# A change to a kernel

A Trainium2 kernel in raw Bass. Each change is traced through the code before it is run; then its result is given, and at the end why.

## The inputs

From the reference program:

~~~python
kernel_name = 'mk_flamingo_gated_d2_seqx_r4_0aa5ad'
~~~

The reference program's inputs, by name, type and shape:

~~~text
x: float32 [16, 128, 256]
ctx_1024: float32 [16, 128, 256]
mask_BxS2_bf0: bool [16, 128]
mask_BxSxS2_ik0: int32 [16, 128, 128]
g_xattn: float32 [2]
g_ffn: float32 [2]
L0_xattn_Wq: float32 [256, 256]
L0_xattn_bq: float32 [256]
L0_xattn_Wk: float32 [256, 256]
L0_xattn_bk: float32 [256]
L0_xattn_Wv: float32 [256, 256]
L0_xattn_bv: float32 [256]
L0_ffn_router_w1: float32 [256, 128]
L0_ffn_router_w2: float32 [128, 16]
L0_ffn_w1: float32 [16, 256, 512]
L0_ffn_w2: float32 [16, 256, 512]
L0_ffn_w3: float32 [16, 512, 256]
L1_xattn_w_q: float32 [256, 256]
L1_xattn_w_k: float32 [256, 256]
L1_xattn_w_v: float32 [256, 256]
L1_xattn_w_o: float32 [256, 256]
L1_xattn_b_o: float32 [256]
L1_ffn_router_w: float32 [256, 32]
L1_ffn_w_gate: float32 [32, 256, 192]
L1_ffn_w_up: float32 [32, 256, 192]
L1_ffn_w_down: float32 [32, 192, 256]
L1_ffn_sh_gate: float32 [256, 512]
L1_ffn_sh_up: float32 [256, 512]
L1_ffn_sh_down: float32 [512, 256]
L1_ffn_sh_gate_w: float32 [256, 1]
~~~

## The kernel

This version passes the check below. Parts that the changes do not touch are left out, as marked.

~~~python
import concourse.bass as bass
from concourse import mybir
from contextlib import ExitStack
ACT = mybir.ActivationFunctionType
ALU = mybir.AluOpType
AX_X = mybir.AxisListType.X
F32 = mybir.dt.float32
BF16 = mybir.dt.bfloat16
F32R = mybir.dt.float32r
I32 = mybir.dt.int32
U8 = mybir.dt.uint8
U32 = mybir.dt.uint32
B, S, D = 16, 128, 256
# ... lines 14 to 26 left out
class Resident:
    def __init__(self, nc, ctx):
        def sb(name, shape, dt=F32):
            return ctx.enter_context(nc.sbuf_tensor(name, shape, dt))
        self.X = sb("X", [128, B, D])
        self.ident = sb("ident", [128, 128])
# ... lines 33 to 43 left out
        self.banks = [ctx.enter_context(nc.psum_tensor(f"bank{i}", [128, 512], F32)) for i in range(8)]
# ... lines 45 to 78 left out
def attention0_phase(nc, r, a, rows, shares, w_raw, raw_in, xtok, xn_dram, x_dram):
# ... lines 80 to 86 left out
    S_BANKS, PT_BANKS, OT = r.banks[0:4], r.banks[4:6], r.banks[7]
    KV, LOW, HIGH = r.banks[6], r.banks[6][:, 0:D], r.banks[6][:, D:2 * D]
# ... lines 89 to 91 left out
    UNIT_BANKS = (r.banks[0], r.banks[1], r.banks[2], r.banks[3], r.banks[6], r.banks[5])
# ... lines 93 to 96 left out
    with ExitStack() as ctx:
        def sb(name, shape, dt=F32):
            return ctx.enter_context(nc.sbuf_tensor("b0_" + name, shape, dt))
        def sem(name):
            return ctx.enter_context(nc.semaphore("b0_" + name))
# ... lines 102 to 117 left out
        P = [sb(f"P{n}", [128, NJ, NG, S]) for n in range(2)]
# ... lines 119 to 129 left out
        hid = P[0][:, :, :, :].rearrange("p j g s -> p (j g s)")
# ... lines 131 to 143 left out
        XK, HID, LOGITS = (r.banks[0:2], r.banks[2:4]), (r.banks[6], r.banks[5]), (r.banks[7], r.banks[4])
        TURNED = r.banks[0:2]
# ... lines 146 to 225 left out
        def _(pool):
# ... lines 227 to 256 left out
            for t in (r.ident, r.ident_bf):
                nc.gpsimd.memset(t[:, :], 0.0).then_inc(zeroed, 1)
            pool.wait_ge(zeroed, 2)
            for t in (r.ident, r.ident_bf):
# ... lines 261 to 269 left out
            nc.gpsimd.tensor_copy(own_cols[:, :, :].rearrange("p o (j n) -> p o j n", j=STRIPS),
                                  r.ident[:, :].rearrange("p (j o n) -> p o j n", j=STRIPS, o=2)).then_inc(own_made, 1)
# ... lines 272 to 303 left out
        def _(pe):
            def rows_and_queries(t):
                if t >= -2:
                    pe.wait_ge(v_sb, t + 3)
                if t + 3 < B:
                    pe.wait_ge(xb_sb, t + 4)
                    for k in range(KD):
                        last = nc.tensor.transpose(LOW[:, k * S:(k + 1) * S], xb[(t + 3) % 2][:, k * 128:(k + 1) * 128],
                                                   r.ident[:, :])
# ... lines 313 to 345 left out
            def turn_p(b, j):
# ... lines 347 to 352 left out
                for g in range(NG):
                    last = nc.tensor.transpose(pt_bank(b, j + 1)[:, g * S:(g + 1) * S], P[b % 2][:, j, g, :], r.ident[:, :])
# ... lines 355 to 365 left out
            def turn_back(b):
                pe.wait_ge(osT_sb, b + 1)
                pe.wait_ge(pt_sb, NJ * b + 3)
                for j in range(NJ):
                    last = nc.tensor.transpose(pt_bank(b + 1, 0)[:, j * S:(j + 1) * S], osT[:, j, :], r.ident[:, :])
                last.then_inc(o_ps, 1)
            def turn_group(g):
# ... lines 373 to 378 left out
                for k in range(KD):
                    for n in range(NB):
                        last = nc.tensor.transpose(XK[g % 2][k][:, n * S:(n + 1) * S],
                                                   XN[:, g * NB + n, k * 128:(k + 1) * 128], r.ident[:, :])
# ... lines 383 to 394 left out
            def logits(g):
# ... lines 396 to 398 left out
                for n in range(NB):
                    b = g * NB + n
                    at_col = PAD - (b % HB) * E0
                    last = nc.tensor.matmul(LOGITS[b // HB][:, 0:S], w2[:, at_col:at_col + 128], hid[:, b * S:(b + 1) * S],
# ... lines 403 to 464 left out
            nc.tensor.transpose(TURNED[0][:, 0:128], atf[:, :, :].rearrange("p h c -> p (h c)"), r.ident[:, :]
# ... lines 466 to 469 left out
            nc.tensor.transpose(TURNED[1][:, 0:128], share[:, :, :].rearrange("p h c -> p (h c)"), r.ident[:, :]
                                ).then_inc(turned_ps, 1)
        @block.scalar
        def _(act):
# ... lines 474 to 484 left out
            def take_p(b, j):
# ... lines 486 to 488 left out
                nc.scalar.copy(pT[j % 2][:, :, :].rearrange("p g s -> p (g s)"), pt_bank(b, j + 1)[:, :]).then_inc(pt_sb, 1)
            def take_sums(b):
# ... lines 491 to 493 left out
                nc.scalar.copy(osT[:, :, :].rearrange("p j s -> p (j s)"), OT[:, :]).then_inc(osT_sb, 1)
# ... lines 495 to 500 left out
            for whole, parts in ((wkv, wkv_parts), (wq, wq_parts)):
                nc.scalar.copy(parts[0][:, :, :], whole[:, :, :]).then_inc(w_hi, 1)
# ... lines 503 to 507 left out
            def take_group(g):
                act.wait_ge(xt_ps, g + 1)
                nc.scalar.copy(rT[:, 1, g * NB * S:(g + 1) * NB * S], XK[g % 2][1][:, :]).then_inc(xt1_sb, 1)
            def silu(g):
                act.wait_ge(h_ps, g + 1)
                nc.scalar.activation(hid[:, g * NB * S:(g + 1) * NB * S], HID[g % 2][:, :], ACT.Silu).then_inc(h_sb, 1)
            def take_unit(u):
                act.wait_ge(unit_ps, u + 1)
                if u < NKEYS:
                    g, half = u // 2, u % 2
                    nc.scalar.copy(r.kT[:, half, g * CG:(g + 1) * CG, :].rearrange("p b s -> p (b s)"), unit_bank(u)[:, :]
                                   ).then_inc(unit_sb, 1)
                else:
# ... lines 521 to 523 left out
                    nc.scalar.copy(r.V[:, n:n + 2, :].rearrange("p b d -> p (b d)"), unit_bank(u)[:, :]).then_inc(unit_sb, 1)
# ... lines 525 to 768 left out
class Attention1Inputs:
# ... lines 770 to 772 left out
    def __init__(self, nc, ctx):
        def sb(name, shape, dt=F32):
            return ctx.enter_context(nc.sbuf_tensor("b1_" + name, shape, dt))
# ... lines 776 to 799 left out
def attention1_phase(nc, r, a, early, w_raw, shared_in, x_dram, wgu, wgu_in):
    NJ, NG, NC, HP = STRIPS, 4, early.NC, 32
    S_BANKS, PT_BANKS, OT = r.banks[0:4], r.banks[4:6], r.banks[7]
    LOW, HIGH = r.banks[6][:, 0:D], r.banks[6][:, D:2 * D]
# ... lines 804 to 815 left out
    with ExitStack() as ctx:
        def sb(name, shape, dt=F32):
            return ctx.enter_context(nc.sbuf_tensor("b1_" + name, shape, dt))
        def sem(name):
            return ctx.enter_context(nc.semaphore("b1_" + name))
# ... lines 821 to 829 left out
        P = [late[:, n * NJ * NG * S:(n + 1) * NJ * NG * S].rearrange("p (j g s) -> p j g s", j=NJ, g=NG) for n in range(2)]
# ... lines 831 to 901 left out
        def _(pe):
            def next_values(u):
                for n in range(2):
                    b = 2 * u + n
                    for k in range(KD):
                        first = (b % 4 * KD + k) * S
                        last = nc.tensor.matmul(r.banks[u][:, n * D:(n + 1) * D], w_raw[b // 4][:, first:first + S], wv[:, k, :],
                                                start=k == 0, stop=k == KD - 1)
                last.then_inc(unit_ps, 1)
            def turn_rows(t):
# ... lines 912 to 922 left out
                for out, x in rows:
                    for k in range(KD):
                        last = nc.tensor.transpose(out[:, k * S:(k + 1) * S], x[:, k * 128:(k + 1) * 128], r.ident[:, :])
# ... lines 926 to 956 left out
            def turn_p(b, j):
# ... lines 958 to 963 left out
                for g in range(NG):
                    last = nc.tensor.transpose(pt_bank(b, TURN_USE[j])[:, g * S:(g + 1) * S], P[b % 2][:, j, g, :], r.ident[:, :])
# ... lines 966 to 979 left out
            def turn_back(b):
                pe.wait_ge(osT_sb, b + 1)
                pe.wait_ge(pt3_sb, b + 1)
                for j in range(NJ):
                    last = nc.tensor.transpose(pt_bank(b + 1, BACK_USE)[:, j * S:(j + 1) * S], osT[:, j, :], r.ident[:, :])
# ... lines 985 to 1024 left out
        def _(act):
# ... lines 1026 to 1031 left out
            def take_p(b, j):
# ... lines 1033 to 1035 left out
                nc.scalar.copy(pT[j % 2][:, :, :].rearrange("p g s -> p (g s)"), pt_bank(b, TURN_USE[j])[:, :]).then_inc(pt_sb, 1)
# ... lines 1037 to 1039 left out
            def take_values(u):
                act.wait_ge(unit_ps, u + 1)
                n = EARLY_V + 2 * u
                nc.scalar.copy(r.V[:, n:n + 2, :].rearrange("p b d -> p (b d)"), r.banks[u][:, :]).then_inc(unit_sb, 1)
# ... lines 1044 to 1065 left out
        def _(dve):
# ... lines 1067 to 1074 left out
            def take_turned(t):
                dve.wait_ge(turned_ps, t + 4)
                part = slice(0 if t + 3 < B else 1, 2 if t >= 1 else 1)
                nc.vector.tensor_copy(turned[t % 2][:, part, :, :].rearrange("p o k s -> p (o k s)"),
                                      r.banks[6][:, part.start * D:part.stop * D]).then_inc(turned_sb, 1)
# ... lines 1080 to 1170 left out
def experts0_phase(nc, r, a, rows, shares, w_raw, raw_in, xtok, xn_dram, x_dram, early):
    NH, NQ, NF = 2, 8, 2 * KF0
    SLOTS = 4 * 128
# ... lines 1174 to 1176 left out
    with ExitStack() as ctx:
        def sb(name, shape, dt=F32):
            return ctx.enter_context(nc.sbuf_tensor("e0_" + name, shape, dt))
        def sem(name):
            return ctx.enter_context(nc.semaphore("e0_" + name))
# ... lines 1182 to 1186 left out
        hid = [sb(f"hid{n}", [128, SLOTS]) for n in range(2)]
# ... lines 1188 to 1194 left out
        XK, G_BANK, U_BANK, EO = r.banks[0:2], r.banks[2:4], r.banks[4:6], r.banks[6:8]
# ... lines 1196 to 1230 left out
        def _(pe):
            def turn_over(e, h):
                pe.wait_ge(tok_in[h], e * 64 + 64)
                pe.wait_ge(xg_sb, e * 2 * NH + 2 * h + A_XG)
                for k in range(KD):
                    for n in range(4):
                        last = nc.tensor.transpose(XK[k][:, n * 128:(n + 1) * 128], xtok[h * 4 + n][:, k * 128:(k + 1) * 128],
                                                   r.ident[:, :])
# ... lines 1239 to 1283 left out
        def _(act):
            for s, ahead in ((sg_sb, A_SG), (hid_sb, A_HID), (y_sb, A_Y), (xg_sb, A_XG), (eo_ps, A_EO)):
                act.sem_inc(s, ahead)
            def split_weights(e, v, n, more=True):
# ... lines 1288 to 1290 left out
                nc.scalar.copy(w_parts[v][n][0][:, :], w_raw[n][:, :]).then_inc(w_hi, 1)
            def split_tokens(e, v, h):
                act.wait_ge(xt_ps, e * NH + h + 1)
                for k in range(KD):
                    nc.scalar.copy(xg[v][0][:, k, h * SLOTS:(h + 1) * SLOTS], XK[k][:, :]).then_inc(xg_hi, 1)
            def turn(i, first_turn, last_turn):
                for v in range(2):
                    e = i * 2 + v
                    more = not (last_turn and v == 1)
                    for f in range(NF):
# ... lines 1301 to 1304 left out
                        nc.scalar.copy(hidden[0][:, f, :], hid[f % 2][:, :]).then_inc(hi_sb, 1)
# ... lines 1306 to 1327 left out
        def _(dve):
# ... lines 1329 to 1338 left out
            def turn(i, first_turn, last_turn):
                for v in range(2):
                    e = i * 2 + v
                    more = not (last_turn and v == 1)
                    for f in range(NF):
# ... lines 1344 to 1348 left out
                        nc.vector.tensor_tensor(hid[f % 2][:, :], sg[f % 2][:, :], U_BANK[f % 2][:, :], ALU.mult
                                                ).then_inc(hid_sb, 1)
                        dve.wait_ge(hi_sb, n + 1)
                        nc.vector.tensor_tensor(hidden[1][:, f, :], hid[f % 2][:, :], hidden[0][:, f, :].bitcast(F32),
# ... lines 1353 to 1366 left out
FT = F1 // 3
KFS = FS // 128
TT, PT = 64, 128
PAIRS = -(-(B * S * TOPK + E1 * (TT - 1)) // PT)
def routing1_phase(nc, r, a, pair, w_raw, spare, shared_in, wgu, wgu_in, w4, tile_expert, tile_rows, tile_dest, xn_dram, xt, x_in):
# ... lines 1372 to 1374 left out
    with ExitStack() as ctx:
        def sb(name, shape, dt=F32):
            return ctx.enter_context(nc.sbuf_tensor("d1_" + name, shape, dt))
        def sem(name):
            return ctx.enter_context(nc.semaphore("d1_" + name))
# ... lines 1380 to 1393 left out
        ex, expert, member, totals, mine, before = (
            table_bf[:, 2 * n * B * E1:2 * (n + 1) * B * E1].bitcast(F32).rearrange("p (b e) -> p b e", b=B) for n in range(6))
# ... lines 1396 to 1407 left out
        earlier = sb("earlier", [128, 128], BF16)
# ... lines 1409 to 1422 left out
        places = sb("places", [128, PT])
# ... lines 1424 to 1441 left out
        XK, LOG = (r.banks[0:2], r.banks[2:4]), r.banks[4:8]
        G_BANK, U_BANK, Y = r.banks[0:2], r.banks[2:4], r.banks[6:8]
        BEFORE, TOTALS = r.banks[4], r.banks[5]
        MAP, TE = r.banks[4], r.banks[5]
# ... lines 1446 to 1458 left out
        def _(pool):
# ... lines 1460 to 1464 left out
            iota(places[:, :], [[1, PT]])
# ... lines 1466 to 1504 left out
        def _(pe):
            def turn_over(t):
# ... lines 1507 to 1510 left out
                for k in range(KD):
                    for n in range(NB):
                        last = nc.tensor.transpose(XK[t % 2][k][:, n * S:(n + 1) * S], xn[t][:, n, k * 128:(k + 1) * 128],
                                                   r.ident[:, :])
# ... lines 1515 to 1532 left out
            def down(i, between=None):
                pe.wait_ge(hid_sb, (i + 1) * KFS)
                for n in range(NB):
                    if i > 0 and n % 2 == 0:
                        pe.wait_ge(y_sb, (i - 1) * NB + n + 2)
                    for f in range(KFS):
                        last = nc.tensor.matmul(Y[n // 2][:, n % 2 * D:(n % 2 + 1) * D], hidden[i % 2][:, f, n * S:(n + 1) * S], wd[:, f, :],
# ... lines 1540 to 1575 left out
            def name_experts(f):
                if f == 0:
                    pe.wait_ge(te_sb, 1)
                    for u in range(2):
                        last = nc.tensor.matmul(TE[0:1, u * 128:(u + 1) * 128], te[:, u:u + 1], r.ident[:, :], start=True, stop=True)
# ... lines 1581 to 1591 left out
        def _(act):
            for t in range(NT):
                act.wait_ge(xt_ps, t + 1)
                nc.scalar.copy(xT[:, 1, t * NB * S:(t + 1) * NB * S], XK[t % 2][1][:, :]).then_inc(xt1_sb, 1)
# ... lines 1596 to 1598 left out
            for m in range(NT * KFS):
# ... lines 1600 to 1604 left out
                nc.scalar.copy(us[m % 2][:, :], U_BANK[m % 2][:, :]).then_inc(us_sb, 1)
        @block.vector
        def _(dve):
# ... lines 1608 to 1611 left out
            def added(i):
                for n in range(NB):
# ... lines 1614 to 1616 left out
                    nc.vector.scalar_tensor_tensor(out=r.X[:, b, :], in0=Y[n // 2][:, n % 2 * D:(n % 2 + 1) * D],
# ... lines 1618 to 1628 left out
            def mark_tile(n):
# ... lines 1630 to 1641 left out
                if n % 2 == 0:
                    nc.vector.tensor_tensor(
                        at_place[n % NMAP], places[:, :].rearrange("p (o n) -> p o n", o=1).broadcast_to((128, UNITS, PT)),
                        place_of[:, :, :].rearrange("p b (k o) -> p (b k) o", o=1)[:, part, :].broadcast_to((128, UNITS, PT)), ALU.is_equal
# ... lines 1646 to 1694 left out
            ch.link(nc.vector.tensor_copy(totals[:, :, :].rearrange("p b e -> p (b e)"), TOTALS[:, :]))
            for b in range(B):
                ch.link(nc.vector.tensor_tensor(upto[:, b + 1, :], upto[:, b, :], totals[:, b, :], ALU.add))
            ch.link(nc.vector.tensor_scalar(whole[:, :], upto[:, B, :], float(TT - 1), None, ALU.add))
            ch.link(nc.vector.tensor_scalar(tiled[:, :], whole[:, :], TT.bit_length() - 1, None, ALU.logical_shift_right))
            ch.link(nc.vector.tensor_copy(ntiles[:, :], tiled[:, :]))
            ch.link(nc.vector.tensor_tensor_scan(ends[:, :], ntiles[:, :], zeros[:, :], 0.0, ALU.add, ALU.add))
            for u in range(2):
                last = nc.vector.tensor_scalar(done[:, u, :], ends[:, :], tile_at[:, u:u + 1], None, ALU.is_le)
            ch.link(last)
            ch.link(nc.vector.tensor_reduce(te[:, :], done[:, :, :], AX_X, ALU.add))
            nc.vector.tensor_scalar(te[:, :], te[:, :], float(E1 - 1), None, ALU.min).then_inc(te_sb, 1)
            ch.link(nc.vector.tensor_tensor(first[:, :], ends[:, :], ntiles[:, :], ALU.subtract))
            ch.link(nc.vector.tensor_scalar(first[:, :], first[:, :], float(TT), None, ALU.mult))
            ch.link(nc.vector.tensor_tensor(before[:, :, :], before[:, :, :], upto[:, 0:B, :], ALU.add))
            ch.link(nc.vector.tensor_tensor(before[:, :, :], before[:, :, :],
                                            first[:, :].rearrange("p (o e) -> p o e", o=1).broadcast_to((128, B, E1)), ALU.add))
            for k in range(TOPK):
                ch.link(nc.vector.tensor_tensor(mine[:, :, :], choice[k][:, :, :], before[:, :, :], ALU.mult))
                ch.link(nc.vector.tensor_reduce(slotf[:, :, k], mine[:, :, :], AX_X, ALU.add))
            ch.link(nc.vector.tensor_copy(slot[:, :, :], slotf[:, :, :]))
            nc.vector.tensor_scalar(parts[0][:, :, :], slot[:, :, :], PT.bit_length() - 1, None, ALU.logical_shift_right)
            ch.link(nc.vector.tensor_scalar(parts[1][:, :, :], slot[:, :, :], PT - 1, None, ALU.bitwise_and))
            nc.vector.tensor_copy(tile_of[:, :, :], parts[0][:, :, :])
            nc.vector.tensor_copy(place_of[:, :, :], parts[1][:, :, :]).then_inc(parts_sb, 1)
            added(0)
            dve.wait_ge(parts_sb, 1)
            for n in range(2):
                mark_tile(n)
            dve.wait_ge(te_ps, 1)
            nc.vector.tensor_copy(tile_expert[:, :, :], TE[0:1, 0:256].rearrange("p (u n) -> p u n", u=2)[:, :, 0:PAIRS])
            mark_tile(2)
            gated(2, 0, 2)
            mark_tile(3)
            mark_tile(4)
            gated(2, 2, KFS)
            mark_tile(5)
            mark_tile(6)
            added(1)
            mark_tile(7)
            gated(3, 0, 3)
            dve.wait_ge(map_ps, ROUNDS)
            nc.vector.tensor_scalar(empty, MAP[:, PAIRS:2 * PAIRS], 0.0, 2.0 ** 20, ALU.is_equal, ALU.mult)
            ch.link(nc.vector.tensor_scalar(found, MAP[:, 0:PAIRS], float(TOPK * B), -1.0, ALU.mult, ALU.add))
            ch.link(nc.vector.tensor_tensor(found, found, MAP[:, PAIRS:2 * PAIRS], ALU.add))
            ch.link(nc.vector.tensor_tensor(tile_dest[:, :], found, empty, ALU.add))
            ch.link(nc.vector.tensor_scalar(clipped[:, :], tile_dest[:, :], TOPK.bit_length() - 1, B * S - 1,
                                            ALU.logical_shift_right, ALU.bitwise_and))
            nc.vector.tensor_copy(tile_rows[:, :], clipped[:, :]).then_inc(rows_sb, 1)
            gated(3, 3, KFS)
            added(2)
            added(3)
def experts1_phase(nc, r, a, pair, w_raw, spare, w4, tile_expert, tile_rows, tile_dest, xn_dram, ys_dram, wgu, wgu_in, xt, x_in, out):
    NBUF, NDOWN = 3, 6
    NXT = len(x_in)
    HALVES = (slice(0, FT), slice(FT, 2 * FT))
    with ExitStack() as ctx:
        def sb(name, shape, dt=F32):
            return ctx.enter_context(nc.sbuf_tensor("e1_" + name, shape, dt))
        def sem(name):
            return ctx.enter_context(nc.semaphore("e1_" + name))
        wt = [[w_raw[v][:, 0:KD * 2 * F1], sb(f"wt{v}_1", [128, KD * 2 * F1])] for v in range(NBUF)]
        NY = 4
        picked = [spare[:, :, :].rearrange("p (u k) d -> p u k d", u=2)]
        idle = [r.kT[:, :, :, :].rearrange("p o b s -> p (o b s)"), r.V[:, :, :].rearrange("p b d -> p (b d)")]
        whole = 2 * TOPK * D
        picked += [t[:, n * whole:(n + 1) * whole].rearrange("p (u k d) -> p u k d", u=2, k=TOPK)
                   for t, n in ((idle[0], 0), (idle[0], 1), (idle[1], 0))]
        rest = idle[1][:, whole:2 * whole]
        wd = [[[p[rows, u, 0:3, :] for u in range(2)] for rows in HALVES] for p in picked[1:NDOWN // 2 + 1]]
        xT = [sb(f"xT{v}", [128, KD, PT]) for v in range(2)]
        sg = [sb(f"sg{v}", [PT, F1]) for v in range(2)]
        hid = [sb(f"hid{v}", [PT, 3, 2, FT]) for v in range(2)]
        hidT = sb("hidT", [2 * FT, 3, PT])
        yt = [t[:, KD * 2 * F1:] for t in w_raw] + [rest[:, v * D:(v + 1) * D] for v in range(4, 8)] + [sb("yt", [128, D])]
        y_out = [sem(f"y_out{v}") for v in range(NXT)]
        wd_in = [sem(f"wd_in{v}") for v in range(NDOWN)]
        xt_ps, xt_sb, wt0_sb, wt1_sb, gu_ps, sg_sb, hid_sb, ht_ps, ht_sb, y_ps, y_sb = (sem(n) for n in (
            "xt_ps", "xt_sb", "wt0_sb", "wt1_sb", "gu_ps", "sg_sb", "hid_sb", "ht_ps", "ht_sb", "y_ps", "y_sb"))
        diag = [sb(f"diag{n}", [128, TOPK, 128]) for n in range(2)]
# ... lines 1775 to 1781 stand in the diff
        @block.sync
        def _(sp):
            def load_down(t):
                for u in range(2):
                    e = sp.value_load(tile_expert[0:1, u, t:t + 1], min_val=0, max_val=E1 - 1)
                    sp.dma_start(wd[t % NDOWN // 2][t % 2][u].rearrange("p c n -> p (c n)"),
                                 a["L1_down"][bass.ds(e, 1), :, :].rearrange("o p n -> p (o n)")).then_inc(wd_in[t % NDOWN], 16)
            for t in range(NDOWN):
                load_down(t)
            for t in range(PAIRS - NDOWN):
                sp.wait_ge(y_ps, t + 1)
                load_down(t + NDOWN)
            for v in range(NXT):
                sp.wait_ge(y_out[v], 16 * len(range(v, PAIRS, NXT)))
            rows = ys_dram.rearrange("(s n u k) d -> s n (u k d)", n=B // 2, u=2, k=TOPK)
            def load_pair(n):
                sp.dma_start(picked[n % NY][:, :, :, :].rearrange("p u k d -> p (u k d)"), rows[:, n, :]).then_inc(p_in[n % NY], 16)
            for n in range(NY):
                load_pair(n)
            for n in range(B // 2):
                sp.wait_ge(even_sb, n + 1)
                if n + NY < B // 2:
                    sp.wait_ge(odd_ps, n + 1)
                    load_pair(n + NY)
                sp.dma_start(out[2 * n, :, :], r.X[:, 2 * n, :]).then_inc(even_out, 16)
            sp.wait_ge(even_out, 16 * B // 2)
        @block.gpsimd
        def _(pool):
            def gather(t):
                pool.wait_ge(xt_ps, t - NXT + 1)
                nc.gpsimd.indirect_dma_start(
                    out=xt[t % NXT][:, :], out_offset=None, in_=xn_dram[:, :],
                    in_offset=bass.IndirectOffsetOnAxis(ap=tile_rows[:, t:t + 1], axis=0)).then_inc(x_in[t % NXT], 16)
            def scatter(t):
                pool.wait_ge(y_sb, t + 1)
                nc.gpsimd.indirect_dma_start(
                    out=ys_dram[:, :], out_offset=bass.IndirectOffsetOnAxis(ap=tile_dest[:, t:t + 1], axis=0),
                    in_=yt[t % NXT][:, :], in_offset=None, bounds_check=TOPK * B * S - 1, oob_is_err=False
                    ).then_inc(y_out[t % NXT], 16)
            for t in range(0, PAIRS, 2):
                for u in (t, t + 1):
                    if u + NXT < PAIRS:
                        gather(u + NXT)
                for u in (t, t + 1):
                    scatter(u)
        @block.tensor
        def _(pe):
            def turn_over(t):
                pe.wait_ge(x_in[t % NXT], (t // NXT + 1) * 16)
                for k in range(KD):
                    last = nc.tensor.transpose(XT[t % 2][:, k * PT:(k + 1) * PT], xt[t % NXT][:, k * 128:(k + 1) * 128],
                                               r.ident[:, :])
                last.then_inc(xt_ps, 1)
            def up(t):
                pe.wait_ge(wt0_sb, t + 1)
                pe.wait_ge(wt1_sb, t + 1)
                pe.wait_ge(xt_sb, t + 1)
                if t >= 2:
                    pe.wait_ge(hid_sb, t - 1)
                for k in range(KD):
                    for u in range(2):
                        last = nc.tensor.matmul(GU[t % 2][half(u), 0:2 * F1], xT[t % 2][:, k, half(u)],
                                                wt[t % NBUF][u][:, k * 2 * F1:(k + 1) * 2 * F1], start=k == 0, stop=k == KD - 1)
                last.then_inc(gu_ps, 1)
# ... lines 1846 to 1861 stand in the diff
                                                    wd[t % NDOWN // 2][s][u][:, c, :], start=c == 0, stop=c == 2)
                        if c == 2:
                            last.then_inc(y_ps, 1)
            for t in (0, 1):
                turn_over(t)
            for t in (0, 1):
                up(t)
            for t in (2, 3):
                turn_over(t)
            for t in range(0, PAIRS, 2):
                if t + 2 < PAIRS:
                    up(t + 2)
                    up(t + 3)
                turn_hidden(t)
                if t + 4 < PAIRS:
                    turn_over(t + 4)
                    turn_over(t + 5)
                down(t)
            pe.wait_ge(xt_sb, PAIRS)
            for n in range(B // 2):
                pe.wait_ge(p_in[n % NY], (n // NY + 1) * 16)
                pe.wait_ge(diag_sb, n + 1)
                if n >= 2:
                    pe.wait_ge(odd_sb, n - 1)
                nc.tensor.matmul(XT[n % 2][:, 0:D], r.ident[:, :], r.X[:, 2 * n + 1, :], start=True, stop=False)
                for k in range(TOPK):
                    last = nc.tensor.matmul(XT[n % 2][:, 0:D], diag[n % 2][:, k, :], picked[n % NY][:, 1, k, :],
                                            start=False, stop=k == TOPK - 1)
                last.then_inc(odd_ps, 1)
        @block.scalar
        def _(act):
            def take_weights(t):
                e = act.value_load(tile_expert[0:1, 0, t:t + 1], min_val=0, max_val=E1 - 1)
                nc.scalar.copy(wt[t % NBUF][0][:, :], wgu[:, bass.ds(e, 1), :].rearrange("p o n -> p (o n)")
                               ).then_inc(wt0_sb, 1)
            def gate(t):
# ... lines 1898 to 1905 stand in the diff
            gate(0)
            take_weights(NBUF)
            gate(1)
            for t in range(0, PAIRS, 2):
                if t + 2 < PAIRS:
                    gate(t + 2)
                    gate(t + 3)
                take_hidden(t)
                if t + 4 < PAIRS:
                    take_weights(t + 4)
                    take_weights(t + 5)
            def spread(n):
                if n >= 2:
                    act.wait_ge(odd_ps, n - 1)
                for k in range(TOPK):
                    last = nc.scalar.activation(diag[n % 2][:, k, :], r.ident[:, :], ACT.Copy, scale=w4[:, 2 * n + 1, k:k + 1])
                last.then_inc(diag_sb, 1)
            spread(0)
            spread(1)
            for n in range(B // 2):
                act.wait_ge(odd_ps, n + 1)
                nc.scalar.copy(r.X[:, 2 * n + 1, :], XT[n % 2][:, 0:D]).then_inc(odd_sb, 1)
                if n + 2 < B // 2:
                    spread(n + 2)
                act.wait_ge(odd_sb, n + 1)
                act.dma_start(out[2 * n + 1, :, :], r.X[:, 2 * n + 1, :]).then_inc(odd_out, 16)
            act.wait_ge(odd_out, 16 * B // 2)
        @block.vector
        def _(dve):
            def take_weights(t):
                e = dve.value_load(tile_expert[0:1, 1, t:t + 1], min_val=0, max_val=E1 - 1)
                nc.vector.tensor_copy(wt[t % NBUF][1][:, :], wgu[:, bass.ds(e, 1), :].rearrange("p o n -> p (o n)")
                                      ).then_inc(wt1_sb, 1)
            def take_tokens(t):
                dve.wait_ge(xt_ps, t + 1)
                nc.vector.tensor_copy(xT[t % 2][:, :, :].rearrange("p k t -> p (k t)"), XT[t % 2][:, 0:D]).then_inc(xt_sb, 1)
            def gated(t):
                dve.wait_ge(sg_sb, t + 1)
                nc.vector.tensor_tensor(hid[t // 2 % 2][:, :, t % 2, :], sg[t % 2][:, :].rearrange("p (c n) -> p c n", c=3),
                                        GU[t % 2][:, F1:2 * F1].rearrange("p (c n) -> p c n", c=3), ALU.mult).then_inc(hid_sb, 1)
            def take_result(t):
                dve.wait_ge(y_ps, t + 1)
                if t >= NXT:
                    dve.wait_ge(y_out[t % NXT], (t // NXT) * 16)
                nc.vector.tensor_copy(yt[t % NXT][:, :], Y[t % 2][:, 0:D]).then_inc(y_sb, 1)
            dve.wait_ge(wgu_in, 16 * E1 // WGU_STEP)
            take_tokens(0)
            take_tokens(1)
            for t in range(NBUF):
                take_weights(t)
            gated(0)
            take_tokens(2)
            take_weights(NBUF)
            gated(1)
            take_tokens(3)
            for t in range(0, PAIRS, 2):
                if t + 2 < PAIRS:
                    gated(t + 2)
                    gated(t + 3)
                if t + 4 < PAIRS:
                    take_tokens(t + 4)
                    take_tokens(t + 5)
                    take_weights(t + 4)
                    take_weights(t + 5)
                take_result(t)
                take_result(t + 1)
            ch = Chain(dve, chain)
            for n in range(B // 2):
                dve.wait_ge(p_in[n % NY], (n // NY + 1) * 16)
                for k in range(TOPK):
                    last = nc.vector.scalar_tensor_tensor(
                        out=r.X[:, 2 * n, :], in0=picked[n % NY][:, 0, k, :], scalar=w4[:, 2 * n, k:k + 1],
                        in1=r.X[:, 2 * n, :], op0=ALU.mult, op1=ALU.add)
                    if k < TOPK - 1:
                        ch.link(last)
                last.then_inc(even_sb, 1)
def build(nc, a, out):
    with ExitStack() as ctx:
        r = Resident(nc, ctx)
        xn_dram, x_dram = (nc.dram_tensor(n, (B * S, D), F32, kind="Internal").ap() for n in ("xn_dram", "x_dram"))
# ... lines 1986 to 2049 left out
~~~

## The check

Each version is built for the chip and then run in the instruction-level simulator with its race detector on. The run must end, and the outputs must be finite and agree with the reference within bounds. A version can fail by a data race, a semaphore race, a deadlock, NaN or inf, wrong values, a read of memory that it has not written, or a refusal by the build. The simulator fills memory that was never written with NaN and refuses most reads of bytes that still belong to an earlier tile. The race detector takes semaphore waits and drains, with what follows from them, as order. Queue order serves between TensorE's matmuls and transposes, except in the row-tile case below; on another engine it does not order a compute instruction's write after an earlier compute instruction's read, whatever the distance. It also counts as data races, when nothing orders them, two engines on one PSUM bank and 32-partition quadrant, reads included; two matmuls from different row tiles of one tiling mode into one bank and quadrant; and two Pool instructions in which different Q7 cores both read or both write the same 16 partitions, the cores being counted from each operand's start partition. A wait on an engine's compute instruction covers its earlier compute instructions. Most reads of SBUF or PSUM bytes last written under another tensor's name are refused, padding included.

## Change 1, to the kernel above

~~~diff
--- before.py
+++ after.py
@@ -1775,7 +1775,7 @@
         p_in = [sem(f"p_in{n}") for n in range(NY)]
         even_sb, diag_sb, odd_ps, odd_sb, chain = (sem(n) for n in ("even_sb", "diag_sb", "odd_ps", "odd_sb", "dve_chain"))
         even_out, odd_out = sem("even_out"), sem("odd_out")
-        XT, GU, HT, Y = r.banks[0:2], r.banks[2:4], r.banks[4], r.banks[6:8]
+        XT, GU, HT, Y = r.banks[0:2], r.banks[2:4], r.banks[4:6], r.banks[6:8]
         def half(u):
             return slice(u * TT, (u + 1) * TT)
         block = ctx.enter_context(nc.Block(no_gpsimd_drain=True))
@@ -1846,16 +1846,16 @@
             def turn_hidden(t):
                 pe.wait_ge(hid_sb, t + 2)
                 for c in range(3):
-                    last = nc.tensor.transpose(HT[:, c * PT:(c + 1) * PT], hid[t // 2 % 2][:, c, :, :].rearrange("p s n -> p (s n)"),
-                                               r.ident[:, :])
-                last.then_inc(ht_ps, 1)
+                    nc.tensor.transpose(HT[min(c, 1)][:, c * PT:(c + 1) * PT], hid[t // 2 % 2][:, c, :, :].rearrange("p s n -> p (s n)"),
+                                        r.ident[:, :]).then_inc(ht_ps, 1)
             def down(t):
                 for s in range(2):
                     pe.wait_ge(wd_in[(t + s) % NDOWN], ((t + s) // NDOWN + 1) * 32)
-                pe.wait_ge(ht_sb, t // 2 + 1)
                 if t >= 2:
                     pe.wait_ge(y_sb, t)
                 for c in range(3):
+                    if c < 2:
+                        pe.wait_ge(ht_sb, t + c + 1)
                     for s in range(2):
                         for u in range(2):
                             last = nc.tensor.matmul(Y[s][half(u), 0:D], hidT[HALVES[s], c, half(u)],
@@ -1898,8 +1898,10 @@
                 act.wait_ge(gu_ps, t + 1)
                 nc.scalar.activation(sg[t % 2][:, :], GU[t % 2][:, 0:F1], ACT.Silu).then_inc(sg_sb, 1)
             def take_hidden(t):
-                act.wait_ge(ht_ps, t // 2 + 1)
-                nc.scalar.copy(hidT[:, :, :].rearrange("p c t -> p (c t)"), HT[:, 0:3 * PT]).then_inc(ht_sb, 1)
+                act.wait_ge(ht_ps, t // 2 * 3 + 1)
+                nc.scalar.copy(hidT[:, 0, :], HT[0][:, 0:PT]).then_inc(ht_sb, 1)
+                act.wait_ge(ht_ps, t // 2 * 3 + 3)
+                nc.scalar.copy(hidT[:, 1:3, :].rearrange("p c t -> p (c t)"), HT[1][:, PT:3 * PT]).then_inc(ht_sb, 1)
             act.wait_ge(wgu_in, 16 * E1 // WGU_STEP)
             for t in range(NBUF):
                 take_weights(t)
~~~

### Trace

1. The diff, hunk by hunk.
   - Banks: `HT` becomes `r.banks[4:6]`, a pair of PSUM banks 4 and 5, where it was bank 4 alone.
   - `turn_hidden`: transpose c goes to `HT[min(c, 1)]` at columns c*128 to (c+1)*128, and each of the three increments `ht_ps`.
   - `down`: the single wait `ht_sb >= t//2+1` is replaced by a wait `ht_sb >= t+c+1` for c = 0 and 1 inside the c loop, after the `y_sb` wait.
   - `take_hidden`: two waits on `ht_ps` and two copies, HT[0] columns 0:128 to `hidT[:, 0, :]` and HT[1] columns 128:384 to `hidT[:, 1:3, :]`, each incrementing `ht_sb`.

2. Bank 5. Is it used by anything else in this phase? `XT` has banks 0 and 1, `GU` 2 and 3, `Y` 6 and 7, so bank 5 was idle here. The earlier phase, `routing1_phase`, used bank 5 as `TE` and `TOTALS`, and `LOG = r.banks[4:8]`. `TE` is read by DVE after `te_ps`, before later DVE work. `experts1_phase` begins a new `nc.Block(no_gpsimd_drain=True)`; bank 4 was likewise last read by DVE as `MAP`. The DVE read of `TE` precedes the one that made `tile_expert`, and then `rows_sb`. For PE's first `turn_hidden(0)`: it waits `hid_sb >= 2`, an increment of DVE's `gated(1)`, later than the `TE` read on the same engine; a wait on a compute instruction covers its engine's earlier compute instructions. So bank 5 is ordered behind that DVE read by the same wait that orders bank 4 behind the `MAP` reads.

3. Values of `ht_ps`. Trip t = 0 gives increments 1, 2, 3; t = 2 gives 4, 5, 6. `take_hidden(0)` waits 0*3+1 = 1, then 3. `take_hidden(2)` waits 4, then 6. The last trip t = PAIRS-2 waits 3*(t/2)+1 and +3. All increments come from PE transposes, which by the Trainium skill's TensorE page complete in program order, so value 1 means c = 0 has landed. The pair loops read t, t+1, so PAIRS is even in the passing code: `PAIRS = -(-(...)//PT)` has its values left out, but `up(t + 3)` under `t + 2 < PAIRS` already rests on it.

4. Values of `ht_sb`. Each trip adds 2. After trip t = 0 it is 2, after t = 2 it is 4. `down(0)` waits 1 at c = 0 and 2 at c = 1. `down(2)` waits 3 and 4. For even t the base is t, since 2*(t/2) = t, and t+c+1 is right. At c = 2 no wait, and chunk 2 was copied with chunk 1 by the second copy. Chunks match: c = 0 covers `hidT[:, 0, :]`, and 1:3 the rest.

5. Bank conflicts inside one trip. ACT reads bank 4 once `ht_ps` reaches 1, while PE writes bank 5 with c = 1 and c = 2. Different banks, no conflict. The second copy reads bank 5 after value 3, that is after both writes there. PE's next instructions after `turn_hidden(0)` are `turn_over(4)` and `turn_over(5)`, banks 0 and 1, and then `down`, banks 6 and 7. No PE write to 4 or 5 until `turn_hidden(2)`.

6. Reuse across trips. Does `turn_hidden(2)` write bank 4 or 5 while ACT reads? `down(0)` precedes it on PE and waits `ht_sb >= 2`, so both copies of trip 0 are complete before the transposes of trip 2. Those waits sit in the c loop at c = 1, still before `up(4)` and `turn_hidden(2)`. Closed.

7. Reuse of `hidT`. It is a single buffer. Trip 0's `down(0)` reads `hidT` as the stationary operand. `take_hidden(2)` first copy writes `hidT[:, 0, :]` after `ht_ps >= 4`, incremented by the first transpose of `turn_hidden(2)`, which follows `down(0)` in PE order. A wait on an engine's compute instruction covers its earlier compute instructions, so all of `down(0)`'s reads precede the write. The second copy waits for 6, later still.

8. `hid` reuse. `gated(t)` writes `hid[t // 2 % 2]`. `gated(4)` writes slot 0, last read by `turn_hidden(0)`. DVE's `gated(4)` waits `sg_sb >= 5`, from ACT's `gate(4)`. In the earlier form, ACT's `take_hidden(0)` waited for all transposes of trip 0 before `gate(4)`. Now `take_hidden(0)` waits for `ht_ps >= 3` in its second half, before `gate(4)`, so the same order holds. Also `gate(4)` waits `gu_ps >= 5` from `up(4)`, after `turn_hidden(0)` on PE.

9. Accumulation groups. Transposes now set their flags in two banks; the transposes in bank 5 (columns 128:256 and 256:384) do not accumulate. Is a clear of bits in bank 5 a harm? Nothing accumulates there. In `down`, four groups are interleaved: Y[0] and Y[1], with u choosing partitions 0:64 or 64:128. The nesting c, s, u is unchanged. Row tiles: `HALVES[s]` chooses contraction partitions 0:FT or FT:2FT, and s also chooses the bank, so two row tiles never share a bank. A wait between c = 0 and c = 1 leaves groups open but nothing else writes 6 and 7.

10. Deadlock with the moved waits. `down(0)` at c = 1 waits ACT's second copy, which needs `ht_ps` 3 from `turn_hidden(0)`, issued earlier on PE. ACT before `take_hidden(0)` runs `gate(2)`, `gate(3)`, needing `up(2)` and `up(3)`, also earlier on PE. `y_sb >= t` comes from DVE `take_result`, which needs `y_ps` of the earlier pair. `take_result(0)` waits `y_ps >= 1`, incremented at c = 2. No cycle.

11. Start-up order: `y_sb` wait at t = 2 orders Y rewriting as before. `down`'s wait on `wd_in` is untouched. Semaphore races: `ht_ps` is raised by PE alone and `ht_sb` by ACT alone, in queue order; `ht_sb >= 1` can be met only by the first copy, since ACT is strict FIFO per the PSUM page.

12. Legality and shape. `hidT` is [2*FT, 3, PT] and F1//3 = FT. The transpose's in is [128, 2*FT], giving 2*FT output partitions, and HT has 128 partitions. The original wrote `HT[:, ...]` with all 128 partitions and copied `HT[:, 0:3*PT]` into `hidT[:, :, :]`, so 2*FT = 128. `hidT[:, 0, :]` is [128, 128] against `HT[0][:, 0:128]`; `hidT[:, 1:3, :]` flattened is [128, 256] against columns 128:384. Both are below 512 columns. ACT may read PSUM.

13. Forecast: no fault was met. The riskiest new access is ACT's read of bank 4 while PE still transposes, and it closes because `HT[min(c, 1)]` sends c = 1 and c = 2 to bank 5; the early write of `hidT[:, 0, :]` closes by `ht_ps >= t // 2 * 3 + 1` following `down(t - 2)` on PE. The run should end with the same values.

Verdict before the run: it passes the check (chance of passing: 95 in 100).

### Result

The version passed the check. It also gave the right result on a Trainium2 chip.

## Why change 1 passed

A near version failed with a data race:

~~~text
PsumBankConflict: PSUM bank conflict (core 0): Activation READ(bank4) and the earlier PE WRITE(bank4) both use PSUM bank 4, partitions 0-31, and nothing orders them: the earlier instruction is PE instruction #5897 and engine Activation is only synchronized with PE instructions through #5895.
Prior Instruction I-13716 :  PE Matmult out=[dt.float32@bank4_set+256:[[512, 128], [1, 128]]] in=[dt.float32@ident_set:[[128, 128], [1, 128]], dt.float32@e1_hid0_set+256:[[384, 128], [1, 128]]] start_tensor_calc=True stop_tensor_calc=True is_transpose=True tile_size=(128, 128) tile_position=(0, 0)  update:S[e1_ht_ps]++1
[cut]
~~~

From that version to this one:

~~~diff
--- before.py
+++ after.py
@@ -1776,5 +1776,5 @@
         even_sb, diag_sb, odd_ps, odd_sb, chain = (sem(n) for n in ("even_sb", "diag_sb", "odd_ps", "odd_sb", "dve_chain"))
         even_out, odd_out = sem("even_out"), sem("odd_out")
-        XT, GU, HT, Y = r.banks[0:2], r.banks[2:4], r.banks[4], r.banks[6:8]
+        XT, GU, HT, Y = r.banks[0:2], r.banks[2:4], r.banks[4:6], r.banks[6:8]
         def half(u):
             return slice(u * TT, (u + 1) * TT)
@@ -1847,5 +1847,5 @@
                 pe.wait_ge(hid_sb, t + 2)
                 for c in range(3):
-                    nc.tensor.transpose(HT[:, c * PT:(c + 1) * PT], hid[t // 2 % 2][:, c, :, :].rearrange("p s n -> p (s n)"),
+                    nc.tensor.transpose(HT[min(c, 1)][:, c * PT:(c + 1) * PT], hid[t // 2 % 2][:, c, :, :].rearrange("p s n -> p (s n)"),
                                         r.ident[:, :]).then_inc(ht_ps, 1)
             def down(t):
@@ -1900,7 +1900,7 @@
             def take_hidden(t):
                 act.wait_ge(ht_ps, t // 2 * 3 + 1)
-                nc.scalar.copy(hidT[:, 0, :], HT[:, 0:PT]).then_inc(ht_sb, 1)
+                nc.scalar.copy(hidT[:, 0, :], HT[0][:, 0:PT]).then_inc(ht_sb, 1)
                 act.wait_ge(ht_ps, t // 2 * 3 + 3)
-                nc.scalar.copy(hidT[:, 1:3, :].rearrange("p c t -> p (c t)"), HT[:, PT:3 * PT]).then_inc(ht_sb, 1)
+                nc.scalar.copy(hidT[:, 1:3, :].rearrange("p c t -> p (c t)"), HT[1][:, PT:3 * PT]).then_inc(ht_sb, 1)
             act.wait_ge(wgu_in, 16 * E1 // WGU_STEP)
             for t in range(NBUF):
~~~

The weak point is ACT's early copy in `take_hidden`. It starts at `act.wait_ge(ht_ps, t // 2 * 3 + 1)`, after the first of three transposes, while PE still issues c = 1 and c = 2. The bank choice `HT[min(c, 1)]`, with `HT` as `r.banks[4:6]`, keeps it right: c = 0 goes to bank 4, c = 1 and 2 to bank 5.

The near version left all three in bank 4. Its message names a PE write at `bank4_set+256` from `e1_hid0_set+256`, which is c = 2, PE #5897. Activation was synchronized only through #5895. Two less is c = 0, so the reader is the early copy of `HT[:, 0:PT]`. Columns 0 to 127 and 256 to 383 do not overlap; the rule is per bank and 32-partition quadrant. The message applies it, and the Trainium skill's PSUM page says a different address in the same bank and quadrant still collides, as a hardware error.

The second copy waits for +3, after both bank 5 writes. Across trips, `down` waits `pe.wait_ge(ht_sb, t + c + 1)` for c = 0 and 1, so both copies end before `turn_hidden(t + 2)` rewrites either bank. `hidT[:, 0, :]` is overwritten only after a transpose that follows `down` on PE.

The trace in hindsight. The forecast was right. Step 5 decided it: the early copy reads bank 4 while c = 1 and c = 2 write bank 5. Step 6 closed reuse across trips and step 7 the single `hidT`. One sentence of step 2 is false: the DVE read of `TE` does not precede the instruction that made `tile_expert`, it is that instruction, `nc.vector.tensor_copy(tile_expert[:, :, :], TE[0:1, 0:256]`; the order it argues for still holds, since `gated(1)` comes later on DVE. The recount agrees: `ht_ps` gives 1 to 3, then 4 to 6; `ht_sb` reaches 2, then 4; the message's `hid` pattern, with a row stride of 384 (3*2*FT) and an inner count of 128, fits step 12's 2*FT = 128.

Step 3 leaned on the left-out values behind `PAIRS` for its evenness, and step 2 on a partly left-out earlier phase for bank 5. The pass settles both for the simulator, and the stated chip run gave the right result.

To carry over. When one wait before a PSUM read is split so that the read starts after part of a group of PE writes, check that the later writes go to another bank, since disjoint columns of one bank and quadrant still collide.
